# A change to a kernel

A Trainium2 kernel in raw Bass. Each change is traced through the code before it is run; then its result is given, and at the end why.

## The inputs

From the reference program:

~~~python
kernel_name = 'mk_adaln_d1_jaxref_r8_395dfc'
_drawn_inputs = setup_inputs
def setup_inputs(seed: int=0):
    np.random.seed(seed)
    _w = jnp.asarray
    def _L0_attn_setup():
        import jax, jax.numpy as jnp
        import numpy as np
        HEADS = 16
        KV_HEADS = 4
        DIM_HEAD = 64
        SCALE = DIM_HEAD ** (-0.5)
        def _rotate_half(x):
            x1, x2 = jnp.split(x, 2, axis=-1)
            return jnp.concatenate((-x2, x1), axis=-1)
        def _rope_freqs(n, d):
            inv_freq = 1.0 / 10000.0 ** (jnp.arange(0, d, 2, dtype=jnp.float32) / d)
            freqs = jnp.einsum('i,j->ij', jnp.arange(n, dtype=jnp.float32), inv_freq)
            return jnp.concatenate((freqs, freqs), axis=-1)
        key = jax.random.key(seed)
        ks = jax.random.split(key, 4)
        b, n, dim = (2, 256, 128)
        inner = HEADS * DIM_HEAD
        s = dim ** (-0.5)
        return {'x': jax.random.normal(ks[0], (b, n, dim), jnp.float32), 'Wq': jax.random.normal(ks[1], (dim, inner), jnp.float32) * s, 'Wkv': jax.random.normal(ks[2], (dim, DIM_HEAD * KV_HEADS * 2), jnp.float32) * s, 'Wo': jax.random.normal(ks[3], (inner, dim), jnp.float32) * s, 'bo': jnp.zeros((dim,), jnp.float32)}
    _L0_attn_in = _L0_attn_setup()
    def _L0_ffn_setup():
        import jax, jax.numpy as jnp
        import numpy as np
        def _binarize(w):
            alpha = jax.lax.stop_gradient(jnp.mean(jnp.abs(w), axis=1, keepdims=True))
            bw = alpha * jnp.sign(w)
            return w + jax.lax.stop_gradient(bw - w)
        key = jax.random.key(seed)
        k1, k2, k3, k4, k5 = jax.random.split(key, 5)
        D, H = (128, 512)
        x = jax.random.normal(k1, (64, 196, D), dtype=jnp.float32)
        w1 = jax.random.normal(k2, (H, D), dtype=jnp.float32) * 0.02
        b1 = jax.random.normal(k3, (H,), dtype=jnp.float32) * 0.02
        w2 = jax.random.normal(k4, (D, H), dtype=jnp.float32) * 0.02
        b2 = jax.random.normal(k5, (D,), dtype=jnp.float32) * 0.02
        return {'x': x, 'w1': w1, 'b1': b1, 'w2': w2, 'b2': b2}
    _L0_ffn_in = _L0_ffn_setup()
    _L0_c = _w((lambda *s: np.random.randn(*s).astype(np.float32) * 0.05)(16, 128))
    _L0_wmod = _w((lambda *s: np.random.randn(*s).astype(np.float32) * 0.05)(128, 6 * 128) * 128 ** (-0.5))
    _d = {'L0_attn_x': _L0_attn_in['x'], 'L0_attn_Wq': _L0_attn_in['Wq'], 'L0_attn_Wkv': _L0_attn_in['Wkv'], 'L0_attn_Wo': _L0_attn_in['Wo'], 'L0_attn_bo': _L0_attn_in['bo'], 'L0_ffn_w1': _L0_ffn_in['w1'], 'L0_ffn_b1': _L0_ffn_in['b1'], 'L0_ffn_w2': _L0_ffn_in['w2'], 'L0_ffn_b2': _L0_ffn_in['b2'], 'L0_c': _L0_c, 'L0_wmod': _L0_wmod}
    _x0 = _d['L0_attn_x']
    _d['L0_attn_x'] = jax.random.normal(jax.random.fold_in(jax.random.key(seed), 1), (16, 256, 128), dtype=_x0.dtype)
    del _x0
    return _d
def setup_inputs(seed=0):
    import zlib
    import numpy as np
    out = dict(_drawn_inputs(seed))
    spreads = {'L0_attn_bo': (0.0, 0.325)}
    factors = {'L0_ffn_w1': 6.708, 'L0_ffn_b1': 8.0, 'L0_ffn_w2': 6.502, 'L0_ffn_b2': 8.0}
    for name, (base, spread) in spreads.items():
        noise = np.random.default_rng([zlib.crc32(name.encode()), seed]).standard_normal(out[name].shape)
        drawn = base * np.exp(spread * noise) if base else spread * noise
        out[name] = jnp.asarray(drawn.astype(out[name].dtype))
    for name, factor in factors.items():
        out[name] = (out[name] * factor).astype(out[name].dtype)
    return out
~~~

## The kernel

This version passes the check below. Parts that the changes do not touch are left out, as marked.

~~~python
from contextlib import ExitStack
import numpy as np
import concourse.bass as bass
from concourse import mybir
F32 = mybir.dt.float32
F32R = mybir.dt.float32r
ALU = mybir.AluOpType
ACT = mybir.ActivationFunctionType
AX = mybir.AxisListType
P = 128
B, N, D = 16, 256, 128
C = N // P
HEADS, KV, DH = 16, 4, 64
GROUP = HEADS // KV
INNER = HEADS * DH
PAIRS = HEADS // 2
QK = HEADS + KV
WIDE = (HEADS + 2 * KV) * DH
FF = 512
KF = FF // P
# ... lines 21 to 37 left out
def unit_banks():
# ... lines 39 to 43 left out
            continue
        if u == ("yT", 0):
            first_half, first_turn = turn % 4, turn
        banks.append(turn % 4)
        turn += 1
# ... lines 49 to 54 stand in the diff
    def __init__(self, t, odd, **holds):
        self.t, self.odd, self.holds = t, odd, holds
        self.number = 2 * t + odd if isinstance(t, int) else None
    def __getattr__(self, name):
        return self.holds.get(name, False)
    def count(self, per, more, batch=0):
        return self.t * (2 * per) + (per * (self.odd + batch) + more)
    def batch(self, ahead):
        return self.t * 2 + (self.odd + ahead)
    def par(self, ahead):
        return (self.odd + ahead) % 2
def attention_steps(eng, body):
    body(Step(-1, 1, prep=True, norm=True))
    body(Step(0, 0, attn=True, prep=True, norm=True))
    with eng.Fori(0, B // 2 - 2) as t:
# ... lines 70 to 83 stand in the diff
            body(Step(t, odd, norm=True, mod=True, ff1=True, ff2=True, store=True))
    for n in range(B - 2, B + 2):
        mlp_step(n // 2, n % 2)
def has(st, u):
    return st.out if u in OUT_UNITS else st.attn if u in LATE_UNITS else st.prep
# ... lines 89 to 92 left out
def slot_order(st, s):
    held = {"scores": st.attn, "pv": st.attn if s >= 1 else st.out, "un": st.attn if s >= 2 else st.out}
    rest, order = units(st, s), []
    for w in WORK:
        if held[w[0]]:
            order.append((None, w))
            if rest and w[0] in ("scores", "pv"):
                order.append(rest.pop(0))
    return order + rest
def nth_unit(st, place):
    mine = sum(has(st, u) for _, u in ALL_UNITS[:place + 1])
    every, late, out = len(ALL_UNITS), len(LATE_UNITS), len(OUT_UNITS)
    first = every - out - late
# ... lines 106 to 118 left out
    before = Step(0, 0, prep=not st.tail, attn=st.number != 0, out=st.number != 0)
# ... lines 120 to 123 left out
def adaln_layer(nc, x, wq, wkv, wo, bo, w1, b1, w2, b2, c, wmod, cos, sin, out):
    ctx = ExitStack()
    with ctx:
        def sb(name, shape, dt=F32):
            return ctx.enter_context(nc.sbuf_tensor(name, shape, dt))
        def sem(name):
            return ctx.enter_context(nc.semaphore(name))
        ident = sb("ident", [P, P])
        ident_r = sb("ident_r", [P, P], F32R)
        minus_half = sb("minus_half", [P, C])
        xa = sb("xa", [P, B, C, D])
        w_all = sb("w_all", [P, WIDE])
# ... lines 136 to 138 left out
        cos_sb = sb("cos_sb", [P, C, DH])
        sin_sb = sb("sin_sb", [P, C, DH])
        w1_sb = sb("w1_sb", [P, KF, D])
        w2_sb = sb("w2_sb", [P, FF])
        alpha1 = sb("alpha1", [P, KF])
        alpha2 = sb("alpha2", [P, 1])
        b1_sb = sb("b1_sb", [P, KF])
# ... lines 146 to 152 stand in the diff
        mod = sb("mod", [P, 6, B])
        gate_sign = sb("gate_sign", [P, B])
        gate_abs = sb("gate_abs", [P, B])
        ga_bo = sb("ga_bo", [P, B])
        gb_alpha = sb("gb_alpha", [P, B])
        gb_b2 = sb("gb_b2", [P, B])
        stats = sb("stats", [P, C, 6])
# ... lines 160 to 163 left out
        xn = sb("xn", [P, C, D])
        h_t = sb("h_t", [P, N])
        h_hi = [sb(f"h_hi{i}", [P, N], F32R) for i in range(2)]
        h_lo = [sb(f"h_lo{i}", [P, N], F32R) for i in range(2)]
# ... lines 168 to 175 left out
        q_hilo = [sb(f"q_hilo{i}", [P, HEADS, N], F32R) for i in range(2)]
# ... lines 177 to 179 left out
        probs = [sb(f"probs{i}", [P, C, 2, N]) for i in range(2)]
        probs_hi = [sb(f"probs_hi{i}", [P, C, 2, N], F32R) for i in range(2)]
        probs_lo = [sb(f"probs_lo{i}", [P, C, 2, N], F32R) for i in range(2)]
        o_un = sb("o_un", [DH + 1, PAIRS, 2, N])
        sums = sb("sums", [P, 16])
        recip = sb("recip", [P, 16])
        recip_hi = sb("recip_hi", [P, 16], F32R)
        recip_lo = sb("recip_lo", [P, 16], F32R)
        recip_parts = [sb(f"recip_parts{i}", [40, N], F32R) for i in range(2)]
        select = sb("select", [64, PAIRS, DH], F32R)
# ... lines 190 to 205 stand in the diff
        w_hi_ready, w_lo_ready = sem("w_hi_ready"), sem("w_lo_ready")
        silu_exp, silu_steps, silu_ready = sem("silu_exp"), sem("silu_steps"), sem("silu_ready")
        c_t_ps, c_t_ready, mod_ps, mod_raw, mod_steps = (
            sem("c_t_ps"), sem("c_t_ready"), sem("mod_ps"), sem("mod_raw"), sem("mod_steps"))
        signs_ready, sign_ps, signs_t_ready = sem("signs_ready"), sem("sign_ps"), sem("signs_t_ready")
        alpha_raw, alpha_ready = sem("alpha_raw"), sem("alpha_ready")
        unit_full = sem("unit_full")
        ln_stats, ln_aggr, ln_var, ln_rstd, ln_out = (
            sem("ln_stats"), sem("ln_aggr"), sem("ln_var"), sem("ln_rstd"), sem("ln_out"))
# ... lines 215 to 218 left out
        ident_r_ready, select_ready = sem("ident_r_ready"), sem("select_ready")
        max_ready, max_t_ready = sem("max_ready"), sem("max_t_ready")
        scores_full, probs_ready, pv_done = sem("scores_full"), sem("probs_ready"), sem("pv_done")
        pool_lo_ready, dve_lo_ready = sem("pool_lo_ready"), sem("dve_lo_ready")
        o_un_ready, recip_ready, recip_hi_ready, recip_lo_ready, o_t_ready = (
            sem("o_un_ready"), sem("recip_ready"), sem("recip_hi_ready"), sem("recip_lo_ready"), sem("o_t_ready"))
        sums_in = [sem(f"sums_in{i}") for i in range(2)]
        recip_in = [sem(f"recip_in{i}") for i in range(2)]
        z_ready, x2_ready = sem("z_ready"), sem("x2_ready")
        mlp_xt_full, mlp_h_ready, mlp_h_hi_ready, mlp_h_lo_ready = (
            sem("mlp_xt_full"), sem("mlp_h_ready"), sem("mlp_h_hi_ready"), sem("mlp_h_lo_ready"))
        ff1_done, gelu_done, ff2_done, mlp_z_ready, mlp_zt_full, y_ready = (
            sem("ff1_done"), sem("gelu_done"), sem("ff2_done"), sem("mlp_z_ready"), sem("mlp_zt_full"), sem("y_ready"))
        y_out = [sem(f"y_out{i}") for i in range(2)]
        block = ctx.enter_context(nc.Block())
        @block.sync
        def _(sp):
            sp.dma_start(xa[:, 0, :, :], x[0].rearrange("(c p) d -> p c d", p=P)).then_inc(x0_in, 16)
            sp.dma_start(c_sb[:, :], c).then_inc(c_in, 16)
            sp.dma_start(wmod_sb[:, :], wmod).then_inc(c_in, 16)
            sp.dma_start(w_all[:, 0:INNER], wq).then_inc(wq_in, 16)
            sp.dma_start(w_all[:, INNER:WIDE], wkv).then_inc(wq_in, 16)
            sp.dma_start(cos_sb[:, :, :], cos.rearrange("(c p) d -> p c d", p=P)).then_inc(rope_in, 16)
            sp.dma_start(sin_sb[:, :, :], sin.rearrange("(c p) d -> p c d", p=P)).then_inc(rope_in, 16)
            sp.dma_start(bo_sb[:, :], bo.rearrange("(p o) -> p o", o=1)).then_inc(bias_in, 16)
# ... lines 244 to 254 stand in the diff
                             q_hilo[st.par(batch)][0:DH, 4 * quarter:4 * quarter + 4, :].bitcast(F32)).then_inc(q_him_in[quarter], 16)
            def maxima(st, quarter, batch):
                sp.wait_ge(max_t_ready, st.count(4, quarter + 1, batch))
                sp.dma_start(q_him[quarter % 2][DH:DH + 1, :, :].bitcast(F32).rearrange("o h (c i) -> o (h c) i", c=C),
                             neg_max_t[quarter % 2][:, :].bitcast(F32)).then_inc(q_him_in[quarter], 16)
            def gather_sums(st, half, batch):
                sp.wait_ge(o_un_ready, st.count(8, 4 * half + 4, batch))
                sp.dma_start(sums[:, :], o_un[DH:DH + 1, 4 * half:4 * half + 4, :, :]
                             .rearrange("o s h (b t) -> o (s h b) t", t=16)).then_inc(sums_in[half], 16)
            def spread_reciprocals(st, half, batch):
                sp.wait_ge(recip_lo_ready, st.count(2, half + 1, batch))
# ... lines 266 to 268 left out
            def step(st):
                if st.attn:
                    maxima(st, 1, 0)
                if st.out:
                    gather_sums(st, 1, -1)
                if st.attn:
                    high_parts(st, 2, 0)
                if st.out:
                    spread_reciprocals(st, 1, -1)
                if st.attn:
                    maxima(st, 2, 0)
                    high_parts(st, 3, 0)
                    maxima(st, 3, 0)
                    gather_sums(st, 0, 0)
                    spread_reciprocals(st, 0, 0)
                if st.prep:
                    high_parts(st, 0, 1)
                    maxima(st, 0, 1)
                    high_parts(st, 1, 1)
# ... lines 288 to 296 left out
        def _(pool):
# ... lines 298 to 305 left out
            def rsqrt(done):
                pool.wait_ge(ln_var, done)
                pool.tensor_tensor(rstd[:, :], var_eps[:, :], minus_half[:, :], ALU.pow).then_inc(ln_rstd, 1)
# ... lines 309 to 322 left out
            def step(st):
                for s in range(PAIRS):
                    if st.norm and s == STATISTICS_AT + 1:
                        rsqrt(st.count(1, 1, 2))
                    for place, w in slot_order(st, s):
                        if w == ("scores", 1):
                            for jc in range(2 if s in ON_POOL else 1):
                                pool.wait_ge(probs_ready, st.count(16, 2 * s + jc + 1))
                                pool.tensor_tensor(probs_lo[s % 2][:, jc, :, :], probs[s % 2][:, jc, :, :],
                                                   probs_hi[s % 2][:, jc, :, :].bitcast(F32),
                                                   ALU.subtract).then_inc(pool_lo_ready, 1)
                        if w[0] == "qkv":
                            rotation(st, *w[1:], 0)
                    for _, w in units(st, s):
                        if w[0] == "qkv":
# ... lines 338 to 350 stand in the diff
            act.activation(c_t[:, :], o_ps[0][:, 0:B], ACT.Copy).then_inc(c_t_ready, 1)
            act.wait_ge(mod_steps, 8)
            act.wait_ge(ident_ready, 1)
            act.activation(ident_r[:, :], ident[:, :], ACT.Copy).then_inc(ident_r_ready, 1)
            for half in range(2):
                act.activation(select[32 * half:32 * half + 32, :, :],
                               ident[0:32, 0:PAIRS].unsqueeze(2).broadcast_to([32, PAIRS, DH]), ACT.Copy).then_inc(select_ready, 1)
            def unit(st, place, u):
                kind, ps, par = u[0], unit_ps[UNIT_BANK[place]], st.par(ahead(u))
                if kind in ("s", "zT", "bc") or (kind == "qkv" and u[2] != 2) or u == ("yT", 0):
                    return
                act.wait_ge(unit_full, nth_unit(st, place))
                if kind == "xT":
                    b = st.batch(1)
                    act.activation(h_t[:, :], ps[:, 0:N], ACT.Identity, scale=mod[:, 1, bass.ds(b, 1)],
                                   bias=mod[:, 0, bass.ds(b, 1)]).then_inc(h_ready, 1)
# ... lines 367 to 371 left out
                if kind == "kt":
                    high = ps[0:DH, :].rearrange("p (g i) -> p g i", g=2)
                    for half in range(2):
                        act.activation(k_hi2[par][half * DH:half * DH + DH, 2 * u[1]:2 * u[1] + 2, :], high,
                                       ACT.Copy).then_inc(k_hi_ready, 1)
                    act.activation(k_lo1[par][0:DH, 2 * u[1]:2 * u[1] + 2, :],
                                   ps[DH:P, :].rearrange("p (g i) -> p g i", g=2), ACT.Copy).then_inc(k_lo_ready, 1)
                if kind == "qt":
                    act.activation(q_hilo[par][:, 2 * u[1]:2 * u[1] + 2, :],
                                   ps[:, :].rearrange("p (h i) -> p h i", h=2), ACT.Copy).then_inc(q_ready, 1)
                if kind == "mT":
                    quarter = u[1]
                    if st.number != (-1, 0, None, None)[quarter]:
                        act.wait_ge(q_him_in[(quarter - 2) % 4], st.count(32, -32 if quarter < 2 else 0, ahead(u) + 1))
                    act.activation(neg_max_t[quarter % 2][:, :], ps[0:4 * C, 0:P], ACT.Copy).then_inc(max_t_ready, 1)
                if kind == "yT":
# ... lines 388 to 393 stand in the diff
                        if place is not None:
                            unit(st, place, w)
                        elif w[0] == "scores":
                            jc = w[1]
                            act.wait_ge(scores_full, st.count(16, 2 * s + jc + 1))
                            act.activation(probs[s % 2][:, jc, :, :].rearrange("p h i -> p (h i)"),
                                           score_ps[jc][:, :], ACT.Exp, scale=SCALE)
                            act.activation(probs_hi[s % 2][:, jc, :, :].rearrange("p h i -> p (h i)"),
                                           score_ps[jc][:, :], ACT.Exp, scale=SCALE).then_inc(probs_ready, 1)
                        elif w[0] == "un":
                            act.wait_ge(pv_done, st.count(8, s - 1))
                            act.activation(o_un[:, (s - 2) % 8, :, :].rearrange("p h i -> p (h i)"), o_ps[s % 2][0:DH + 1, :],
                                           ACT.Copy).then_inc(o_un_ready, 1)
                    for _, w in units(st, s):
                        if w[0] == "qkv":
                            (ch, n), heads = w[1:], 4 if w[2] == 2 else 8
                            k = QKV_ORDER.index((ch, n))
# ... lines 411 to 444 stand in the diff
            def row(b, ch):
                return xa[:, bass.ds(b, 1), ch, :].rearrange("p b d -> p (b d)")
            def statistics(done, b):
                for ch in range(C):
                    ins = dve.bn_stats(stats[:, ch, :], row(b, ch))
                ins.then_inc(ln_stats, 1)
                dve.wait_ge(ln_stats, done)
                dve.memset(pause[:, :], 0.0)
                for ch in range(C):
                    ins = dve.bn_aggr(mean_var[:, ch, :], stats[:, ch, :])
                ins.then_inc(ln_aggr, 1)
                dve.wait_ge(ln_aggr, done)
                dve.tensor_scalar(var_eps[:, :], mean_var[:, :, 1], EPS, None, ALU.add).then_inc(ln_var, 1)
            def normalise_tokens(done, b):
                dve.wait_ge(ln_rstd, done)
                for ch in range(C):
                    ins = dve.tensor_scalar(xn[:, ch, :], row(b, ch), mean_var[:, ch, 0:1], rstd[:, ch:ch + 1],
                                            ALU.subtract, ALU.mult)
                ins.then_inc(ln_out, 1)
            for i in range(2):
# ... lines 465 to 475 stand in the diff
            dve.tensor_copy(mod[:, :, :], o_ps[1][:, 0:6 * B].rearrange("p (k b) -> p k b", k=6)).then_inc(mod_raw, 1)
            dve.wait_ge(mod_raw, 1)
            for k in (1, 4):
                dve.tensor_scalar(mod[:, k, :], mod[:, k, :], 1.0, None, ALU.add)
            dve.wait_ge(bias_in, 16 * (2 + KF))
            for n, k in enumerate((2, 5)):
                dve.tensor_scalar(gate_sign[:, :], mod[:, k, :], 0.0, 2.0, ALU.is_ge, ALU.mult)
# ... lines 483 to 490 left out
                bias, into = ((bo_sb, ga_bo), (b2_sb, gb_b2))[n]
                dve.tensor_scalar(into[:, :], mod[:, k, :], bias[:, 0:1], None, ALU.mult).then_inc(mod_steps, 1)
            def unit(st, place, u):
                kind, ps, par = u[0], unit_ps[UNIT_BANK[place]], st.par(ahead(u))
# ... lines 495 to 500 left out
                if kind == "qkv":
                    ch, n = u[1:]
# ... lines 503 to 520 left out
                if kind == "bc":
                    for h in range(2):
                        ins = dve.tensor_tensor(o_t[h * DH:h * DH + DH, u[1], :], o_un[0:DH, u[1], h, :],
                                                ps[h * DH:h * DH + DH, 0:N], ALU.mult)
                    ins.then_inc(o_t_ready, 1)
                if kind == "zT":
                    b = st.batch(-1)
                    dve.tensor_tensor(xa[:, bass.ds(b, 1), :, :].rearrange("p b c d -> p (b c) d"),
                                      ps[:, 0:N].rearrange("p (c d) -> p c d", c=C),
                                      xa[:, bass.ds(b, 1), :, :].rearrange("p b c d -> p (b c) d"),
                                      ALU.add).then_inc(x2_ready, 1)
            def reciprocals(st, half, batch):
                dve.wait_ge(sums_in[half], st.count(16, 16, batch))
                dve.reciprocal(recip[:, :], sums[:, :]).then_inc(recip_ready, 1)
                dve.wait_ge(recip_ready, st.count(2, half + 1, batch))
                dve.tensor_copy(recip_hi[:, :], recip[:, :]).then_inc(recip_hi_ready, 1)
# ... lines 537 to 550 stand in the diff
                        reciprocals(st, 0, 0)
                    for place, w in slot_order(st, s):
                        if place is not None:
                            unit(st, place, w)
                    if st.attn and s not in ON_POOL:
# ... lines 556 to 590 stand in the diff
            pe.wait_ge(ident_ready, 1)
            pe.wait_ge(silu_ready, 1)
            pe.transpose(o_ps[0][:, 0:B], c_silu[:, :], ident[0:B, 0:B]).then_inc(c_t_ps, 1)
            pe.wait_ge(c_t_ready, 1)
            for k in range(6):
                ins = pe.matmul(o_ps[1][:, k * B:(k + 1) * B], wmod_sb[:, k * D:(k + 1) * D], c_t[:, :], start=True, stop=True)
            ins.then_inc(mod_ps, 1)
# ... lines 598 to 618 left out
            def unit(st, place, u):
                kind, ps, par = u[0], unit_ps[UNIT_BANK[place]], st.par(ahead(u))
# ... lines 621 to 623 left out
                if kind == "xT":
                    pe.wait_ge(ln_out, st.count(1, 1, 1))
                    for ch in range(C):
                        ins = pe.transpose(ps[:, ch * P:(ch + 1) * P], xn[:, ch, :], ident[:, :])
# ... lines 628 to 675 left out
                if kind == "zT":
                    pe.wait_ge(z_ready, st.count(1, 1, -1))
                    for ch in range(C):
                        ins = pe.transpose(ps[:, ch * P:(ch + 1) * P], z_sb[:, ch * P:(ch + 1) * P], ident[:, :])
                ins.then_inc(unit_full, 1)
            def scores(st, s, jc):
                par, g, k = st.par(0), 2 * s // GROUP, 2 * s + jc
                if s % 4 == 0 and jc == 0:
                    pe.wait_ge(k_lo_ready, st.count(2, s // 4 + 1))
                if s % 2 == 0 and jc == 0:
                    pe.wait_ge(q_him_in[s // 2], st.count(32, 32))
                if st.number != 0 or s > 0:
                    pe.wait_ge(probs_ready, st.count(16, k - 1))
                js, hs, ps = slice(jc * P, (jc + 1) * P), slice(2 * s, 2 * s + 2), score_ps[jc]
                pe.matmul(ps[:, :], k_hi2[par][:, g, js],
                          q_hilo[par][:, hs, :].rearrange("p h i -> p (h i)"), start=True, stop=False)
                pe.matmul(ps[:, :], k_lo1[par][:, g, js],
                          q_him[s // 2 % 2][:, s % 2 * 2:s % 2 * 2 + 2, :].rearrange("p h i -> p (h i)"),
                          start=False, stop=True).then_inc(scores_full, 1)
            def product_with_v(st, s, part):
                pair, par = (s - 1) % 8, st.par(0 if s >= 1 else -1)
                i, g = pair % 2, 2 * pair // GROUP
                if part == 0:
                    pe.wait_ge(probs_ready, st.count(16, 2 * s))
                    if st.number != 0 or s >= 3:
                        pe.wait_ge(o_un_ready, st.count(8, s - 2))
                if part >= 2:
                    on_pool, every = sum(q <= pair for q in ON_POOL), 8 + len(ON_POOL)
                    batch = 0 if s >= 1 else -1
                    if part == 3 and pair not in ON_POOL:
                        pe.wait_ge(dve_lo_ready, st.count(16 - every, pair + 1 - on_pool, batch))
                    else:
                        last_first = part == 2 and pair in ON_POOL
                        pe.wait_ge(pool_lo_ready, st.count(every, pair + 1 + on_pool - last_first, batch))
                p, v, chunks = [(probs_hi, v_hi, (0, 1)), (probs_hi, v_lo, (0, 1)),
                                (probs_lo, v_hi, (0,)), (probs_lo, v_hi, (1,))][part]
                for jc in chunks:
                    ins = pe.matmul(o_ps[i][0:DH + 1, :], v[par][:, jc, g, :], p[i][:, jc, :, :].rearrange("p h i -> p (h i)"),
# ... lines 714 to 734 stand in the diff
                        pe.wait_ge(gelu_done, st.count(KF, 0, -1))
                    for k in range(KF):
                        into = ff1_ps[st.par(0)][k // 2][:, (k % 2) * N:(k % 2) * N + N]
                        pe.matmul(into, s1t[:, k, :], h_hi[st.par(0)][:, :], start=True, stop=False)
                        ins = pe.matmul(into, s1t[:, k, :], h_lo[st.par(0)][:, :], start=False, stop=True)
                    ins.then_inc(ff1_done, 1)
                if st.store:
                    pe.wait_ge(mlp_z_ready, st.count(1, 1, -2))
# ... lines 743 to 750 stand in the diff
                        pe.wait_ge(mlp_z_ready, st.count(1, 0, -2))
                    for k in range(KF):
# ... lines 753 to 776 stand in the diff
def rotary_tables():
    inv_freq = (1.0 / 10000.0 ** (np.arange(0, DH, 2, dtype=np.float32) / np.float32(DH))).astype(np.float32)
    freqs = np.arange(N, dtype=np.float32)[:, None] * inv_freq[None, :]
    cos, sin = np.cos(freqs), np.sin(freqs)
    return (np.concatenate([cos, cos], 1).astype(np.float32), np.concatenate([-sin, sin], 1).astype(np.float32))
# ... lines 782 to 793 left out
~~~

## The check

Each version is built for the chip and then run in the instruction-level simulator with its race detector on. The run must end, and the outputs must be finite and agree with the reference within bounds. A version can fail by a data race, a semaphore race, a deadlock, NaN or inf, wrong values, a read of memory that it has not written, or a refusal by the build. The simulator fills memory that was never written with NaN and refuses most reads of bytes that still belong to an earlier tile.

## Change 1, to the kernel above

~~~diff
--- before.py
+++ after.py
@@ -49,6 +49,7 @@
     return banks
 UNIT_BANK = unit_banks()
 STATISTICS_AT, NORMALISE_AT, RECIPROCALS_AT = 4, 6, (6, 2)
+SIGNS_AT = 5
 ON_POOL = (0, 7)
 WORK = [("un",), ("scores", 0), ("scores", 1), ("pv", 0), ("pv", 1), ("pv", 2), ("pv", 3)]
 class Step:
@@ -70,14 +71,18 @@
         body(Step(t, 1, attn=True, prep=True, out=True, norm=True))
         body(Step(t, 2, attn=True, prep=True, out=True, norm=True))
     body(Step(B // 2 - 2, 1, attn=True, prep=True, out=True, norm=True))
-    body(Step(B // 2 - 2, 2, attn=True, prep=True, out=True))
+    body(Step(B // 2 - 2, 2, attn=True, prep=True, out=True, norm=True))
     body(Step(B // 2 - 1, 1, attn=True, out=True))
     body(Step(B // 2, 0, out=True, tail=True))
-def mlp_steps(eng, body):
+def mlp_steps(eng, body, first=False):
     def mlp_step(t, odd):
         n = 2 * t + odd
         body(Step(t, odd, norm=n < B - 2, mod=-1 <= n < B - 1, ff1=0 <= n < B, ff2=1 <= n <= B, store=n >= 2))
-    for n in range(-2, 4):
+    if first:
+        mlp_step(-1, 0)
+        mlp_step(-1, 1)
+        return
+    for n in range(4):
         mlp_step(n // 2, n % 2)
     with eng.Fori(2, B // 2 - 1) as t:
         for odd in range(2):
@@ -146,7 +151,6 @@
         b2_sb = sb("b2_sb", [P, 1])
         bo_sb = sb("bo_sb", [P, 1])
         c_sb = sb("c_sb", [B, D])
-        c_exp = sb("c_exp", [B, D])
         c_silu = sb("c_silu", [B, D])
         c_t = sb("c_t", [P, B])
         wmod_sb = sb("wmod_sb", [P, 6 * D])
@@ -190,16 +194,16 @@
         o_t = sb("o_t", [P, PAIRS, N])
         z_sb = sb("z_sb", [P, N])
         g_sb = [probs[i][:, :, :, :].rearrange("p c h i -> p (c h) i") for i in range(2)]
-        sign1 = w_all[:, 0:FF].rearrange("p (k d) -> p k d", k=KF)
-        sign2 = w_all[:, FF:2 * FF]
-        s1t = q_hilo[0][:, 0:2, :].rearrange("p a (b d) -> p (a b) d", b=2)
-        s2t = o_t[:, 0:2, :].rearrange("p a (b d) -> p (a b) d", b=2)
+        s1t = sb("s1t", [P, KF, P], F32R)
+        sign1 = probs[0][:, 0, :, :].rearrange("p h (k d) -> p (h k) d", k=2)
+        sign2 = probs[0][:, 1, :, :].rearrange("p h i -> p (h i)")
+        s2t = w_all[:, 0:FF].rearrange("p (k f) -> p k f", k=KF)
         g_sb = [probs[i][:, :, :, :].rearrange("p c h i -> p (c h) i") for i in range(2)]
-        y_sb = [w_all[:, 2 * FF + i * C * D:2 * FF + (i + 1) * C * D].rearrange("p (c d) -> p c d", c=C) for i in range(2)]
+        y_sb = [w_all[:, FF + i * C * D:FF + (i + 1) * C * D].rearrange("p (c d) -> p c d", c=C) for i in range(2)]
         def banks(name, n):
             return [ctx.enter_context(nc.psum_tensor(f"{name}{i}", [P, 512], F32)) for i in range(n)]
         score_ps, o_ps, unit_ps = banks("score_ps", 2), banks("o_ps", 2), banks("unit_ps", 4)
-        ff1_ps = [(score_ps[0], score_ps[1]), (unit_ps[2], unit_ps[3])]
+        mlp_xt_ps, mlp_zt_ps, ff1_ps = score_ps[0], score_ps[1], [unit_ps[0:2], unit_ps[2:4]]
         x0_in, x_in, wq_in, wo_in, rope_in = sem("x0_in"), sem("x_in"), sem("wq_in"), sem("wo_in"), sem("rope_in")
         c_in, ffw_in, bias_in = sem("c_in"), sem("ffw_in"), sem("bias_in")
         consts_ready, ident_zero, ident_ready = sem("consts_ready"), sem("ident_zero"), sem("ident_ready")
@@ -244,11 +248,11 @@
             sp.dma_start(b2_sb[:, :], b2.rearrange("(p o) -> p o", o=1)).then_inc(bias_in, 16)
             for k in range(KF):
                 sp.dma_start(b1_sb[:, k:k + 1], b1[k * P:(k + 1) * P].rearrange("(p o) -> p o", o=1)).then_inc(bias_in, 16)
+            sp.dma_start(w1_sb[:, :, :], w1.rearrange("(k p) d -> p k d", p=P)).then_inc(ffw_in, 16)
+            sp.dma_start(w2_sb[:, :], w2).then_inc(ffw_in, 16)
             for b in range(1, B, 5):
                 sp.dma_start(xa[:, b:b + 5, :, :], x[b:b + 5].rearrange("b (c p) d -> p b c d", p=P)).then_inc(x_in, 16)
             sp.dma_start(wo_sb[:, :, :], wo.rearrange("(s p) n -> p s n", p=P)).then_inc(wo_in, 16)
-            sp.dma_start(w1_sb[:, :, :], w1.rearrange("(k p) d -> p k d", p=P)).then_inc(ffw_in, 16)
-            sp.dma_start(w2_sb[:, :], w2).then_inc(ffw_in, 16)
             def high_parts(st, quarter, batch):
                 sp.wait_ge(q_ready, st.count(8, 2 * quarter + 2, batch))
                 sp.dma_start(q_him[quarter % 2][0:DH, :, :].bitcast(F32),
@@ -338,13 +342,14 @@
                             rotation(st, *w[1:], 1)
             rsqrt(1)
             attention_steps(pool, step)
-            with pool.Fori(0, B // 2) as t:
-                rsqrt(t * 2 + (B + 1))
-                rsqrt(t * 2 + (B + 2))
+            rsqrt(B + 2)
+            with pool.Fori(0, B // 2 - 1) as t:
+                rsqrt(t * 2 + (B + 3))
+                rsqrt(t * 2 + (B + 4))
         @block.scalar
         def _(act):
             act.wait_ge(c_in, 32)
-            act.activation(c_exp[:, :], c_sb[:, :], ACT.Exp, scale=-1.0).then_inc(silu_exp, 1)
+            act.activation(c_silu[:, :], c_sb[:, :], ACT.Exp, scale=-1.0).then_inc(silu_exp, 1)
             act.wait_ge(wq_in, 32)
             act.activation(w_hi[:, :], w_all[:, :], ACT.Copy).then_inc(w_hi_ready, 1)
             act.wait_ge(c_t_ps, 1)
@@ -388,6 +393,35 @@
                     b = st.batch(-1)
                     act.activation(z_sb[:, :], ps[:, 0:N], ACT.Identity, scale=mod[:, 2, bass.ds(b, 1)],
                                    bias=ga_bo[:, bass.ds(b, 1)]).then_inc(z_ready, 1)
+            def signs():
+                act.wait_ge(ffw_in, 32)
+                act.activation(sign1[:, :, :], w1_sb[:, :, :], ACT.Sign).then_inc(signs_ready, 1)
+                act.activation(sign2[:, :], w2_sb[:, :], ACT.Sign).then_inc(signs_ready, 1)
+                act.wait_ge(sign_ps, 1)
+                act.activation(s1t[:, :, :], score_ps[0][:, :].rearrange("p (k f) -> p k f", k=KF), ACT.Copy).then_inc(signs_t_ready, 1)
+                act.activation(s2t[:, :, :], score_ps[1][:, :].rearrange("p (k f) -> p k f", k=KF), ACT.Copy).then_inc(signs_t_ready, 1)
+            def mlp_step(st):
+                if st.number == 0:
+                    act.wait_ge(alpha_ready, 1)
+                if st.mod:
+                    b = st.batch(1)
+                    act.wait_ge(mlp_xt_full, st.count(1, 1, 1))
+                    if st.number != -1:
+                        act.wait_ge(mlp_h_lo_ready, st.count(1, 0, 1))
+                    act.activation(h_t[:, :], mlp_xt_ps[:, 0:N], ACT.Identity, scale=mod[:, 4, bass.ds(b, 1)],
+                                   bias=mod[:, 3, bass.ds(b, 1)]).then_inc(mlp_h_ready, 1)
+                    act.wait_ge(mlp_h_ready, st.count(1, 1, 1))
+                    act.activation(h_hi[st.par(1)][:, :], h_t[:, :], ACT.Copy).then_inc(mlp_h_hi_ready, 1)
+                if st.store:
+                    b, par = st.batch(-2), st.par(0)
+                    act.wait_ge(ff2_done, st.count(1, 1, -2))
+                    act.activation(z_sb[:, :], o_ps[par][:, 0:N], ACT.Identity, scale=gb_alpha[:, bass.ds(b, 1)],
+                                   bias=gb_b2[:, bass.ds(b, 1)]).then_inc(mlp_z_ready, 1)
+                if st.ff1:
+                    act.wait_ge(ff1_done, st.count(1, 1))
+                    for k in range(KF):
+                        act.activation(g_sb[st.par(0)][:, k, :], ff1_ps[st.par(0)][k // 2][:, (k % 2) * N:(k % 2) * N + N],
+                                       ACT.Gelu, scale=alpha1[:, k:k + 1], bias=b1_sb[:, k:k + 1]).then_inc(gelu_done, 1)
             def step(st):
                 for s in range(PAIRS):
                     for place, w in slot_order(st, s):
@@ -411,34 +445,11 @@
                             act.wait_ge(rot_summed, st.count(6, k + 1, 1))
                             act.activation(qk_rot[:, ch, 8 * n:8 * n + heads, 0, :], rot_sum[k % 2][:, 0:heads, :],
                                            ACT.Copy).then_inc(rot_high, 1)
+                    if st.number == -1 and s == SIGNS_AT:
+                        signs()
+                    if st.tail and s == 0:
+                        mlp_steps(act, mlp_step, first=True)
             attention_steps(act, step)
-            act.wait_ge(ffw_in, 32)
-            act.activation(sign1[:, :, :], w1_sb[:, :, :], ACT.Sign).then_inc(signs_ready, 1)
-            act.activation(sign2[:, :], w2_sb[:, :], ACT.Sign).then_inc(signs_ready, 1)
-            act.wait_ge(sign_ps, 1)
-            act.activation(s1t[:, :, :], score_ps[0][:, :].rearrange("p (k f) -> p k f", k=KF), ACT.Copy).then_inc(signs_t_ready, 1)
-            act.activation(s2t[:, :, :], score_ps[1][:, :].rearrange("p (k f) -> p k f", k=KF), ACT.Copy).then_inc(signs_t_ready, 1)
-            act.wait_ge(alpha_ready, 1)
-            def mlp_step(st):
-                if st.mod:
-                    b = st.batch(1)
-                    act.wait_ge(mlp_xt_full, st.count(1, 1, 1))
-                    if st.number != -1:
-                        act.wait_ge(mlp_h_lo_ready, st.count(1, 0, 1))
-                    act.activation(h_t[:, :], unit_ps[0][:, 0:N], ACT.Identity, scale=mod[:, 4, bass.ds(b, 1)],
-                                   bias=mod[:, 3, bass.ds(b, 1)]).then_inc(mlp_h_ready, 1)
-                    act.wait_ge(mlp_h_ready, st.count(1, 1, 1))
-                    act.activation(h_hi[st.par(1)][:, :], h_t[:, :], ACT.Copy).then_inc(mlp_h_hi_ready, 1)
-                if st.store:
-                    b, par = st.batch(-2), st.par(0)
-                    act.wait_ge(ff2_done, st.count(1, 1, -2))
-                    act.activation(z_sb[:, :], o_ps[par][:, 0:N], ACT.Identity, scale=gb_alpha[:, bass.ds(b, 1)],
-                                   bias=gb_b2[:, bass.ds(b, 1)]).then_inc(mlp_z_ready, 1)
-                if st.ff1:
-                    act.wait_ge(ff1_done, st.count(1, 1))
-                    for k in range(KF):
-                        act.activation(g_sb[st.par(0)][:, k, :], ff1_ps[st.par(0)][k // 2][:, (k % 2) * N:(k % 2) * N + N],
-                                       ACT.Gelu, scale=alpha1[:, k:k + 1], bias=b1_sb[:, k:k + 1]).then_inc(gelu_done, 1)
             mlp_steps(act, mlp_step)
         @block.vector
         def _(dve):
@@ -465,11 +476,11 @@
                 dve.memset(recip_parts[i][:, :].bitcast(F32), 0.0)
                 dve.memset(k_lo1[i][DH:DH + 1, :, :].bitcast(F32), 1.0).then_inc(consts_ready, 1)
             dve.wait_ge(silu_exp, 1)
-            dve.tensor_scalar(c_exp[:, :], c_exp[:, :], 1.0, None, ALU.add).then_inc(silu_steps, 1)
+            dve.tensor_scalar(c_silu[:, :], c_silu[:, :], 1.0, None, ALU.add).then_inc(silu_steps, 1)
             dve.wait_ge(silu_steps, 1)
-            dve.reciprocal(c_exp[:, :], c_exp[:, :]).then_inc(silu_steps, 1)
+            dve.reciprocal(c_silu[:, :], c_silu[:, :]).then_inc(silu_steps, 1)
             dve.wait_ge(silu_steps, 2)
-            dve.tensor_tensor(c_silu[:, :], c_sb[:, :], c_exp[:, :], ALU.mult).then_inc(silu_ready, 1)
+            dve.tensor_tensor(c_silu[:, :], c_sb[:, :], c_silu[:, :], ALU.mult).then_inc(silu_ready, 1)
             dve.wait_ge(w_hi_ready, 1)
             dve.tensor_tensor(w_lo[:, :], w_all[:, :], w_hi[:, :].bitcast(F32), ALU.subtract).then_inc(w_lo_ready, 1)
             dve.wait_ge(mod_ps, 1)
@@ -537,14 +548,39 @@
                 dve.wait_ge(recip_hi_ready, st.count(2, half + 1, batch))
                 dve.tensor_tensor(recip_lo[:, :], recip[:, :], recip_hi[:, :].bitcast(F32),
                                   ALU.subtract).then_inc(recip_lo_ready, 1)
+            def alphas():
+                dve.wait_ge(ffw_in, 32)
+                dve.tensor_reduce(alpha1[:, :], w1_sb[:, :, :], AX.X, ALU.add, apply_absolute_value=True)
+                dve.tensor_reduce(alpha2[:, :], w2_sb[:, :], AX.X, ALU.add, apply_absolute_value=True).then_inc(alpha_raw, 1)
+                dve.wait_ge(alpha_raw, 1)
+                dve.tensor_scalar(alpha1[:, :], alpha1[:, :], 1.0 / D, None, ALU.mult)
+                dve.tensor_scalar(gb_alpha[:, :], mod[:, 5, :], alpha2[:, 0:1], 1.0 / FF, ALU.mult, ALU.mult).then_inc(alpha_ready, 1)
+            def mlp_step(st):
+                if st.norm and st.number != -2:
+                    statistics(st.count(1, B + 1, 2), st.batch(2))
+                if st.mod:
+                    dve.wait_ge(mlp_h_hi_ready, st.count(1, 1, 1))
+                    dve.tensor_tensor(h_lo[st.par(1)][:, :], h_t[:, :], h_hi[st.par(1)][:, :].bitcast(F32),
+                                      ALU.subtract).then_inc(mlp_h_lo_ready, 1)
+                if st.norm and st.number != -2:
+                    dve.wait_ge(mlp_xt_full, st.count(1, 0, 2))
+                    normalise_tokens(st.count(1, B + 1, 2), st.batch(2))
+                if st.store:
+                    b, par = st.batch(-2), st.par(0)
+                    dve.wait_ge(mlp_zt_full, st.count(1, 1, -2))
+                    if st.number not in (2, 3):
+                        dve.wait_ge(y_out[par], st.t * 16 + -16)
+                    dve.tensor_tensor(y_sb[par][:, :, :], mlp_zt_ps[:, 0:N].rearrange("p (c d) -> p c d", c=C),
+                                      xa[:, bass.ds(b, 1), :, :].rearrange("p b c d -> p (b c) d"),
+                                      ALU.add).then_inc(y_ready, 1)
             def step(st):
                 for s in range(PAIRS):
                     if st.norm and s == STATISTICS_AT:
                         if st.number == -1:
                             dve.wait_ge(x_in, 48)
-                        statistics(st.count(1, 1, 2), st.batch(2))
+                        statistics(st.count(1, 1, 2), 0 if st.number == B - 2 else st.batch(2))
                     if st.norm and s == NORMALISE_AT:
-                        normalise_tokens(st.count(1, 1, 2), st.batch(2))
+                        normalise_tokens(st.count(1, 1, 2), 0 if st.number == B - 2 else st.batch(2))
                     if st.out and s == RECIPROCALS_AT[1]:
                         reciprocals(st, 1, -1)
                     if st.attn and s == RECIPROCALS_AT[0]:
@@ -556,35 +592,15 @@
                         dve.wait_ge(probs_ready, st.count(16, 2 * s + 2))
                         dve.tensor_tensor(probs_lo[s % 2][:, 1, :, :], probs[s % 2][:, 1, :, :],
                                           probs_hi[s % 2][:, 1, :, :].bitcast(F32), ALU.subtract).then_inc(dve_lo_ready, 1)
+                    if st.number == -1 and s == SIGNS_AT:
+                        alphas()
+                    if st.tail and s == 0:
+                        mlp_steps(dve, mlp_step, first=True)
             dve.wait_ge(x0_in, 16)
             statistics(1, 0)
             normalise_tokens(1, 0)
             dve.wait_ge(rope_in, 32)
             attention_steps(dve, step)
-            dve.wait_ge(ffw_in, 32)
-            dve.tensor_reduce(alpha1[:, :], w1_sb[:, :, :], AX.X, ALU.add, apply_absolute_value=True)
-            dve.tensor_reduce(alpha2[:, :], w2_sb[:, :], AX.X, ALU.add, apply_absolute_value=True).then_inc(alpha_raw, 1)
-            dve.wait_ge(alpha_raw, 1)
-            dve.tensor_scalar(alpha1[:, :], alpha1[:, :], 1.0 / D, None, ALU.mult)
-            dve.tensor_scalar(gb_alpha[:, :], mod[:, 5, :], alpha2[:, 0:1], 1.0 / FF, ALU.mult, ALU.mult).then_inc(alpha_ready, 1)
-            def mlp_step(st):
-                if st.mod:
-                    dve.wait_ge(mlp_h_hi_ready, st.count(1, 1, 1))
-                    dve.tensor_tensor(h_lo[st.par(1)][:, :], h_t[:, :], h_hi[st.par(1)][:, :].bitcast(F32),
-                                      ALU.subtract).then_inc(mlp_h_lo_ready, 1)
-                if st.norm:
-                    if st.number != -2:
-                        dve.wait_ge(mlp_xt_full, st.count(1, 0, 2))
-                    statistics(st.count(1, B + 1, 2), st.batch(2))
-                    normalise_tokens(st.count(1, B + 1, 2), st.batch(2))
-                if st.store:
-                    b, par = st.batch(-2), st.par(0)
-                    dve.wait_ge(mlp_zt_full, st.count(1, 1, -2))
-                    if st.number not in (2, 3):
-                        dve.wait_ge(y_out[par], st.t * 16 + -16)
-                    dve.tensor_tensor(y_sb[par][:, :, :], unit_ps[1][:, 0:N].rearrange("p (c d) -> p c d", c=C),
-                                      xa[:, bass.ds(b, 1), :, :].rearrange("p b c d -> p (b c) d"),
-                                      ALU.add).then_inc(y_ready, 1)
             mlp_steps(dve, mlp_step)
         @block.tensor
         def _(pe):
@@ -714,21 +730,20 @@
                                     start=part == 0 and jc == 0, stop=part == 3)
                 if part == 3:
                     ins.then_inc(pv_done, 1)
-            def step(st):
+            def signs():
+                pe.wait_ge(signs_ready, 2)
+                for k in range(KF):
+                    pe.transpose(score_ps[0][:, k * P:(k + 1) * P], sign1[:, k, :], ident[:, :])
+                for k in range(KF):
+                    ins = pe.transpose(score_ps[1][:, k * P:(k + 1) * P], sign2[:, k * P:(k + 1) * P], ident[:, :])
+                ins.then_inc(sign_ps, 1)
+            def mlp_step(st):
+                if st.number == -2:
+                    pe.wait_ge(probs_ready, 2 * B * PAIRS)
                 if st.number == 0:
-                    pe.wait_ge(consts_ready, 5)
-                    pe.wait_ge(select_ready, 2)
-                    pe.wait_ge(wo_in, 16)
-                for s in range(PAIRS):
-                    for place, w in slot_order(st, s):
-                        if place is not None:
-                            unit(st, place, w)
-                        elif w[0] == "scores":
-                            scores(st, s, w[1])
-                        elif w[0] == "pv":
-                            product_with_v(st, s, w[1])
-            attention_steps(pe, step)
-            def mlp_step(st):
+                    pe.wait_ge(x2_ready, B)
+                if st.number == 1:
+                    pe.wait_ge(o_un_ready, B * PAIRS)
                 if st.ff1:
                     pe.wait_ge(mlp_h_lo_ready, st.count(1, 1))
                     if st.number not in (0, 1):
@@ -743,8 +758,15 @@
                     if st.number != 2:
                         pe.wait_ge(y_ready, st.count(1, 0, -2))
                     for ch in range(C):
-                        ins = pe.transpose(unit_ps[1][:, ch * P:(ch + 1) * P], z_sb[:, ch * P:(ch + 1) * P], ident[:, :])
+                        ins = pe.transpose(mlp_zt_ps[:, ch * P:(ch + 1) * P], z_sb[:, ch * P:(ch + 1) * P], ident[:, :])
                     ins.then_inc(mlp_zt_full, 1)
+                if st.norm:
+                    pe.wait_ge(ln_out, st.count(1, B + 1, 2))
+                    if st.number != -2:
+                        pe.wait_ge(mlp_h_ready, st.count(1, 0, 2))
+                    for ch in range(C):
+                        ins = pe.transpose(mlp_xt_ps[:, ch * P:(ch + 1) * P], xn[:, ch, :], ident[:, :])
+                    ins.then_inc(mlp_xt_full, 1)
                 if st.ff2:
                     pe.wait_ge(gelu_done, st.count(KF, 0))
                     if st.number not in (1, 2):
@@ -753,24 +775,25 @@
                         ins = pe.matmul(o_ps[st.par(-1)][:, 0:N], s2t[:, k, :], g_sb[st.par(-1)][:, k, :],
                                         start=k == 0, stop=k == KF - 1)
                     ins.then_inc(ff2_done, 1)
-                if st.norm:
-                    pe.wait_ge(ln_out, st.count(1, B + 1, 2))
-                    if st.number != -2:
-                        pe.wait_ge(mlp_h_ready, st.count(1, 0, 2))
-                    for ch in range(C):
-                        ins = pe.transpose(unit_ps[0][:, ch * P:(ch + 1) * P], xn[:, ch, :], ident[:, :])
-                    ins.then_inc(mlp_xt_full, 1)
-            pe.wait_ge(signs_ready, 2)
-            pe.wait_ge(probs_ready, 2 * B * PAIRS)
-            pe.wait_ge(o_un_ready, B * PAIRS)
-            pe.wait_ge(z_ready, B)
-            pe.wait_ge(x2_ready, B)
-            for k in range(KF):
-                pe.transpose(score_ps[0][:, k * P:(k + 1) * P], sign1[:, k, :], ident[:, :])
-            for k in range(KF):
-                ins = pe.transpose(score_ps[1][:, k * P:(k + 1) * P], sign2[:, k * P:(k + 1) * P], ident[:, :])
-            ins.then_inc(sign_ps, 1)
-            pe.wait_ge(signs_t_ready, 2)
+            def step(st):
+                if st.number == 0:
+                    pe.wait_ge(consts_ready, 5)
+                    pe.wait_ge(select_ready, 2)
+                    pe.wait_ge(wo_in, 16)
+                    pe.wait_ge(signs_t_ready, 2)
+                for s in range(PAIRS):
+                    for place, w in slot_order(st, s):
+                        if place is not None:
+                            unit(st, place, w)
+                        elif w[0] == "scores":
+                            scores(st, s, w[1])
+                        elif w[0] == "pv":
+                            product_with_v(st, s, w[1])
+                    if st.number == -1 and s == SIGNS_AT:
+                        signs()
+                    if st.tail and s == 0:
+                        mlp_steps(pe, mlp_step, first=True)
+            attention_steps(pe, step)
             mlp_steps(pe, mlp_step)
 _ORDER = ["L0_attn_x", "L0_attn_Wq", "L0_attn_Wkv", "L0_attn_Wo", "L0_attn_bo", "L0_ffn_w1", "L0_ffn_b1",
           "L0_ffn_w2", "L0_ffn_b2", "L0_c", "L0_wmod"]
~~~

### Trace

1. Hunks in order.
 - `SIGNS_AT = 5`.
 - Attention step 14 gains `norm=True`. `mlp_steps` gains `first`, which runs n = -2, -1; the plain call starts at 0.
 - `c_exp` goes, and `c_silu` is used in place.
 - `s1t` becomes its own [P,4,128] F32R buffer. `sign1`/`sign2` move to `probs[0]`, `s2t` to `w_all[:, 0:512]`, `y_sb` to `w_all` columns 512 to 1023.
 - `mlp_xt_ps` and `mlp_zt_ps` are score banks 0 and 1; `ff1_ps` takes unit banks 0-1 and 2-3.
 - The w1/w2 DMAs are issued before the bulk x DMAs.
 - Pool: `rsqrt(B + 2)` and a loop of 7 trips.
 - ACT, DVE, PE: signs and alphas move into step -1 at s=5; the first two MLP steps move into the tail at s=0. DVE runs statistics before `h_lo`. PE's norm transposes precede ff2, and its entry waits move.

2. Layer-norm counts. Attention `count(1,1,2)` is n+3: step -1 gives 2, step 0 gives 3, a middle step 6 gives 9, step 13 gives 16, the new step 14 gives 17. `Step(6,2)` has number 14 = B-2, so `0 if st.number == B - 2` picks batch 0 rather than 16; no access goes out of bounds. Step 15 has no norm. MLP `count(1,B+1,2)` is n+19: n=-2 gives 17, which DVE skips (`st.number != -2`) because it already exists; n=-1 gives 18, n=13 gives 32. Pool: 17 inside step 14, then 18, then 19/20 up to 31/32 at t=6. Every wait has exactly one producer.

3. Is batch 0 final when step 14 normalises it? `zT` uses `st.batch(-1)`, so xa[0] was updated in step 1, thirteen steps earlier on DVE itself. Later traffic through PE's unit banks and `unit_full` lies between. xn from count 17 has no overwriter in step 15; the next writer is n=-1, behind `dve.wait_ge(mlp_xt_full, st.count(1, 0, 2))` = 1, which PE's n=-2 transposes supply. `var_eps` is rewritten for 18 only after DVE waited `ln_rstd` 17. Closed.

4. c_silu in place. ACT writes exp, `silu_exp`; DVE adds 1, waits `silu_steps` 1; reciprocal, waits 2; the multiply reads `c_silu` and writes the same elements, then `silu_ready`, which PE awaits. Same access pattern, no shifted overlap.

5. Signs at step -1, s=5. ACT waits `ffw_in` 32 (two DMAs of 16) and writes `probs[0]`: `[:,0,:,:]` is [2,256], giving [4,128] like `w1_sb`; `[:,1,:,:]` gives 512. PE waits `signs_ready` 2, transposes into the score banks and raises `sign_ps`. ACT waits it, copies `s1t` and `s2t`, and `signs_t_ready` becomes 2. Could step 0's scores overwrite an unread bank? `pe.wait_ge(signs_t_ready, 2)` heads step 0. Could step 0's exp overwrite sign data still being read? ACT waited `sign_ps`. Both close.

6. Does `s2t` overwrite `w_all` while DVE forms `w_lo`? DVE issues `w_lo` before the `mod` copy and all `mod_steps`; ACT does `act.wait_ge(mod_steps, 8)` before any step. The Trainium skill says the DVE queue is strict FIFO and warns that its DRAIN does not make data visible to a later reader. This is a WAR, where completion of the later instruction follows the earlier one's reads; further, PE's unprinted qkv code presumably awaits `w_lo_ready`, but that is not needed here. ACT's own `w_hi` read precedes likewise, with `w_hi_ready` awaited by DVE in that chain. The DMA writes to `w_all` ended at `wq_in` 32. `y_sb` columns do not meet `s2t` columns: 512+512 = 1024 ≤ 1536.

7. Can s=5 deadlock? ACT at the end of its s=5 needs `ffw_in` and PE's arrival at its s=5, and PE needs ACT's signs. Pool at s=5 needs `ln_var` 2 from DVE s=4, which needs `x_in` 48, pure DMA. DVE's alphas need `ffw_in` and its own `alpha_raw`. The printed rotation waits concern the same slots. No cycle is visible.

8. Alphas: both reduces complete before `alpha_raw` is passed, and `mod[:, 5, :]` was ready after `mod_steps` 7. ACT awaits `alpha_ready` at n=0, before the first Gelu; `gb_alpha` is first used at n=2.

9. Tail, first MLP steps. PE n=-2 waits `probs_ready` 2·16·8 = 256, all exps, so score bank 0 has no reader; `ln_out` 17; transposes; `mlp_xt_full` 1. ACT n=-1 waits `count(1,1,1)` = 1, writes `h_t`, waits `mlp_h_ready` 1, writes `h_hi[0]`. DVE: statistics 18, waits `mlp_h_hi_ready` 1, writes `h_lo[0]`, then normalises after `ln_rstd` 18. Pool reaches `rsqrt(18)` freely, since the tail has no scores or qkv for it. PE n=-1 waits `ln_out` 18 and `mlp_h_ready` 1, so ACT has read the bank, then `mlp_xt_full` 2. None of these awaits the tail's reciprocals or later `un` copies, so no cycle. `h_hi[0]` was last used by batch 15's projection, and `h_t` for batch 15 too, both in step 14.

10. Bank reuse in the main MLP. ff1 at n=0 writes unit banks 0-1. Did an attention unit still read them? `if st.number == 0: pe.wait_ge(x2_ready, B)` covers the last zT, which follows yT through z_ready, so dropping the `z_ready` wait is covered. At n=1 ff2 writes `o_ps[0]`, behind `o_un_ready` 128. Gelu into `probs[0]`/`probs[1]` follows `ff1_done`, issued after PE waited `pool_lo_ready` and `dve_lo_ready` for the last subtractions that read `probs`.

11. Middle trip n=6. PE ff1 waits `mlp_h_lo_ready` 7 and `gelu_done` 4·5=20, so batch 4 has left banks 0-1. Store waits `mlp_z_ready` 5 and `y_ready` 4, then writes bank 1. Norm waits `ln_out` 25 and `mlp_h_ready` 8, which ACT gives after `mlp_xt_full` 8 from n=5. ff2 waits `gelu_done` 24, and `mlp_z_ready` 4. ACT store waits `ff2_done` 5, issued after PE's z transpose at n=5, so `z_sb` is free. DVE normalise waits `mlp_xt_full` 8. DVE's y write waits `y_out` 32. ACT's mod waits `mlp_h_lo_ready` 7 before rewriting `h_t`; `h_hi[1]` was released by `ff1_done` 6 at n=5.

12. Last trips. n=14: mod batch 15, no norm; `mlp_xt_full` 16 came from n=13. n=16: ff2 of batch 15 with `gelu_done` 64. n=17: store of 15. SP's store loop is left out; steps -2 and -1 had `store` false, so a plain call would lose nothing.

13. Operands: `s1t` F32R pairs with F32R `h_hi`/`h_lo`; `s2t` and `g_sb` are both F32. All PSUM writes by PE are fp32. Space grows by 2048 - 512 = 1536 bytes per partition; the total cannot be formed since several buffers are left out. That is the residual risk.

14. Forecast: no failing access found. The riskiest new access is the tail transpose into score bank 0 while attention finishes, closed by `pe.wait_ge(probs_ready, 2 * B * PAIRS)`; next is `s2t` over `w_all`, closed by `act.wait_ge(mod_steps, 8)`. A pass is expected.

Verdict before the run: it passes the check (chance of passing: 84 in 100).

### Result

The version passed the check.

## Why change 1 passed

A near version failed with a data race:

~~~text
PsumBankConflict: PSUM bank conflict (core 0): Activation READ(unit_ps0) and the earlier DVE READ(unit_ps0) both use PSUM bank 4, partitions 0-31, and nothing orders them: the earlier instruction is DVE instruction #1104 and engine Activation is only synchronized with DVE instructions through #1103.
Prior Instruction I-2928 : DVE TensorTensor wait:S[unit_full]>=759 out=[dt.float32@o_t_set+256:[[2048, 64], [1, 256]]] in=[dt.float32@o_un_set+512:[[4096, 64], [1, 256]], dt.float32@unit_ps0_set:[[512, 64], [1, 256]]] op=AluOpType.mult 
[cut]
~~~

From that version to this one:

~~~diff
--- before.py
+++ after.py
@@ -409,5 +409,5 @@
                     if st.number != -1:
                         act.wait_ge(mlp_h_lo_ready, st.count(1, 0, 1))
-                    act.activation(h_t[:, :], unit_ps[0][:, 0:N], ACT.Identity, scale=mod[:, 4, bass.ds(b, 1)],
+                    act.activation(h_t[:, :], mlp_xt_ps[:, 0:N], ACT.Identity, scale=mod[:, 4, bass.ds(b, 1)],
                                    bias=mod[:, 3, bass.ds(b, 1)]).then_inc(mlp_h_ready, 1)
                     act.wait_ge(mlp_h_ready, st.count(1, 1, 1))
~~~

The easiest place to break was the MLP work moved into the attention tail, where attention units are still draining the four `unit_ps` banks. `mlp_xt_ps, mlp_zt_ps, ff1_ps = score_ps[0], score_ps[1], ...` puts the transposed tokens in a score bank. The printed attention readers of `score_ps` are ACT's own exponentials, and PE writes it only after `pe.wait_ge(probs_ready, 2 * B * PAIRS)` (256). ACT then waits `mlp_xt_full`. The MLP reuses the unit banks only from n=0 on, behind `pe.wait_ge(x2_ready, B)`.

The near version differs in one line: ACT still read `unit_ps[0][:, 0:N]`. DVE's `bc` multiply (I-2928, `unit_full` >= 759) reads that bank, and the message says ACT is ordered only through DVE #1103, not #1104. The ACT instruction is cut off, but this line is the only difference from the version that passed, so it is this activation. Its `mlp_xt_full` wait does not cover that DVE read. Before the change the same read was safe because PE waited `x2_ready` for `B` ahead of every MLP transpose. That version would also read a bank that PE's MLP transpose did not write (not run that far).

The rule is from the message and the Trainium skill's PSUM page: two engines must not touch one bank and quadrant unordered, reads against reads included.

The trace in hindsight. The forecast was right. Step 9 decided it: score bank 0 is free at `probs_ready` 256, and ACT reads it after `mlp_xt_full` 1; step 10 closed the unit banks with `x2_ready`. Recounted: `ln_out` 17 at n=-2, `mlp_xt_full` 8 at n=5, `gelu_done` 20 and 24 at n=6, and 2048 - 512 = 1536 bytes all hold.

Step 3 leans on an unnamed ordering ("Later traffic ... lies between"). Step 6 guesses with "presumably". Step 9's last users of `h_hi[0]` and `h_t`, step 12's SP store loop and step 13's space total rest on left-out lines. The pass settles those doubts for the check only, not for the chip.

To carry over. When work moves into a phase that still uses some PSUM banks, check that every consumer names the bank its producer now writes, and that its wait also covers other engines' earlier reads of that bank.
